# A change to a kernel

A Trainium2 kernel in raw Bass. Each change is traced through the code before it is run; then its result is given, and at the end why.

## The inputs

The reference program's inputs, by name, type and shape:

~~~text
x: float32 [16, 256, 256]
ctx_1024: float32 [16, 256, 256]
L0_attn_w_attn: float32 [768, 256]
L0_attn_w_proj: float32 [256, 256]
L0_xattn_W_diff: float32 [256, 256]
L0_xattn_b_diff: float32 [256]
L0_xattn_ln_g: float32 [256]
L0_xattn_ln_b: float32 [256]
L0_xattn_W1: float32 [1024, 256]
L0_xattn_b1: float32 [1024]
L0_xattn_W2: float32 [256, 1024]
L0_xattn_b2: float32 [256]
L0_ffn_w_router: float32 [256]
L0_ffn_W_qkv: float32 [768, 256]
L0_ffn_W_out: float32 [256, 256]
L0_ffn_g1: float32 [256]
L0_ffn_g2: float32 [256]
L0_ffn_W1: float32 [682, 256]
L0_ffn_W2: float32 [682, 256]
L0_ffn_W3: float32 [256, 682]
~~~

## The kernel

This version passes the check below. Parts that the changes do not touch are left out, as marked.

~~~python
from contextlib import ExitStack
import numpy as np
import concourse.bass as bass
from concourse import mybir
F32 = mybir.dt.float32
F32R = mybir.dt.float32r
BF16 = mybir.dt.bfloat16
ALU = mybir.AluOpType
ACT = mybir.ActivationFunctionType
AX = mybir.AxisListType
B, T, D = 16, 256, 256
P = 128
TT = T // P
DC = D // P
NH, HD = 16, 16
R = 128
MLP = 1024
FF = 682
# ... lines 19 to 26 left out
for _name, _n in (("ident", P), ("tri_ones", P), ("head_block", P),
                  ("tie_mask", TT * T), ("iota", 1), ("iota_row", P), ("even", 1), ("odd", 1),
# ... lines 29 to 34 left out
a_done+ b_up_1+ b_gelu_0+ a_normed b_mean b_glo_2+ a_kept+ c_dput+ c_xo+ b_ghi_0+ b_up_2+ c_h2tp+ b_down_0+
a_proj+ b_gelu_1+ b_glo_3+ b_ghi_1+ c_h2put+ a_yhi+ b_normed c_gate_0+ a_tlo b_gelu_2+ b_o+ b_up_3+ b_down_1+
# ... lines 37 to 39 left out
c_scat+ b_vq c_ylo+ c_normed a_kout a_k c_sbc c_done+ c_rscore a_rstd b_diff a_val b_log c_rank b_dtp a_vput
# ... lines 41 to 43 left out
b_fnormed a_state a_scput_4 c_etp_0 a_score_0 c_w1 c_w7 c_max_3 c_etput_0 b_hlo c_etput_1 c_exp_2 c_score_1
# ... lines 45 to 54 left out
        self.sem, self.per_row = sem, per_row
    def __call__(self, b, k=None):
        return self.sem, b * self.per_row + (self.per_row if k is None else k)
def first(b):
    return isinstance(b, int) and b == 0
# ... lines 60 to 74 left out
def decoder(nc, x, ctx_in, ctx_t, consts, vec_bc, vec_cols, w_a, w_proj, w_diff, w_1, w_2, w_cqk, w_cv, w_out, w_gu, w_3, out):
    ctx = ExitStack()
    with ctx:
# ... lines 78 to 95 left out
        wa = pair("w_attn", [P, DC, 3 * D])
        wp = pair("w_proj", [P, DC, D])
        wd = sb("w_diff", [P, DC, D])
        w1 = pair("w_mlp1", [P, DC, MLP])
        w2 = pair("w_mlp2", [P, MLP // P, D])
        wcv = sb("w_ffn_v", [P, DC, D])
        wo = sb("w_ffn_out", [P, DC, D])
        wgu = pair("w_ffn_gu", [P, DC, 2 * FF])
# ... lines 104 to 107 left out
        a_tr = pair("a_tr", [P, DC, T])
# ... lines 109 to 115 left out
        qT = sb("qT", [P, DC, T])
        qM = sb("qT_by_parity", [P, DC, TT, 2, P])
        kT = sb("kT", [P, DC, T])
# ... lines 119 to 130 left out
        b_s0 = pair("b_s0", [P, 512])
# ... lines 132 to 154 left out
        before = sb("before", [P, 3 * T], BF16)
        sel_t = sb("select_by_rank", [P, T], F32R)
# ... lines 157 to 159 left out
        c_hs = pair("c_hs", [P, DC, R])
# ... lines 161 to 183 left out
        bank = [ctx.enter_context(nc.psum_tensor(f"bank{n}", [P, 512], F32)) for n in range(8)]
        a0, a1, a2, b0, b1, c0, c1, c2 = bank
        A_SCORES = (a0, a1, a2, b1)
        loads = [
            *[(w_a[:, k, :], 3 * D, (wa[0][:, k, :], wa[1][:, k, :])) for k in range(DC)],
            (w_proj, DC * D, tuple(w[:, :, :].rearrange("p k n -> p (k n)") for w in wp)),
            *[(w_1[:, k, :], MLP, (w1[0][:, k, :], w1[1][:, k, :]), ln_g_col[:, k:k + 1]) for k in range(DC)],
            *[(w_2[:, 4 * k:4 * k + 4, :].rearrange("p k n -> p (k n)"), 4 * D,
               tuple(w[:, 4 * k:4 * k + 4, :].rearrange("p k n -> p (k n)") for w in w2)) for k in range(2)],
            *[(w_gu[:, k, h * FF:(h + 1) * FF], FF, tuple(w[:, k, h * FF:(h + 1) * FF] for w in wgu),
# ... lines 194 to 205 left out
        a_tp, a_thi, a_tlo, a_qk, a_qout, a_kout, a_phi, a_mask = (
            sig("a_tp"), sig("a_thi"), sig("a_tlo"), sig("a_qk", 2), sig("a_qout", 2), sig("a_kout", 2),
# ... lines 208 to 211 left out
        a_score, a_scput, a_att, a_y, a_yhi, a_ylo, a_proj, a_done = (
            sig("a_score", TT), sig("a_scput", 8), sig("a_att", TT), sig("a_y"), sig("a_yhi"), sig("a_ylo"),
            sig("a_proj"), sig("a_done"))
# ... lines 215 to 223 left out
        b_fmean, b_frstd, b_fnormed, b_fb2, b_htp, b_hhi, b_hlo = (
            sig("b_fmean", 2 * TT), sig("b_frstd", 2), sig("b_fnormed", TT), sig("b_fb2"), sig("b_htp"),
            sig("b_hhi"), sig("b_hlo"))
        b_up, b_gelu, b_ghi, b_glo, b_down = sig("b_up", 4), sig("b_gelu", 8), sig("b_ghi", 4), sig("b_glo", 4), sig("b_down", 4)
# ... lines 228 to 238 left out
        c_o, c_xo, c_h2put, c_h2rms, c_h2tp, c_h2hi, c_h2lo = (
            sig("c_o"), sig("c_xo"), sig("c_h2put", 2), sig("c_h2rms", 4), sig("c_h2tp"), sig("c_h2hi"), sig("c_h2lo"))
        c_gu, c_tanh, c_gate, c_gtp, c_gthi, c_gtlo, c_ff, c_y, c_yhi, c_ylo, c_scat, c_done = (
            sig("c_gu", 3), sig("c_tanh", 2), sig("c_gate", 4), sig("c_gtp", 2), sig("c_gthi", 2), sig("c_gtlo", 2),
            sig("c_ff"), sig("c_y"), sig("c_yhi"), sig("c_ylo"), sig("c_scat"), sig("c_done"))
# ... lines 244 to 256 left out
        GATE = ((c1, c2, 0, 3 * P), (c0, c1, 3 * P, FF - 3 * P))
        G_BANK = (c2, c0)
# ... lines 259 to 310 left out
        def _(pool):
            nc.gpsimd.memset(ones_bf[:, :], 1.0).then_inc(ones_set.sem, 1)
            pool.wait_ge(const_in.sem, 16)
            add_bc = lambda out_, in_, vec: nc.gpsimd.tensor_tensor(
                out_, in_, vec.unsqueeze(1).broadcast_to([P, TT, D]), ALU.add)
            def power(b, source, in_, eps, out_, done):
                pool.wait_ge(*source(b))
                pool.sem_inc(passed.sem, 1)
                nc.gpsimd.tensor_scalar(out_, in_, eps, None, ALU.add).then_inc(done.sem, 1)
                pool.wait_ge(*done(b, 1))
                nc.gpsimd.tensor_tensor(out_, out_, C["minus_half"][:, 0:out_.shape[1]], ALU.pow).then_inc(done.sem, 1)
            def a_rstd_(b):
                power(b, a_mean, a_mv[:, :, 1], LN_EPS, a_rs[:, :], a_rstd)
            def a_kept_(b):
                if not first(b):
# ... lines 326 to 330 left out
            def low(out_, full, high, done):
                nc.gpsimd.tensor_tensor(out_, full, high.bitcast(F32), ALU.subtract).then_inc(done.sem, 1)
            def a_ylo_(b):
                pool.wait_ge(*a_yhi(b))
                low(flat(a_tr[1][:, :, :]), flat(a_norm[:, :, :]), flat(a_tr[0][:, :, :]), a_ylo)
            def b_rstd_(b):
                power(b, b_mean, b_mv[:, :, 1], LN_EPS, b_rs[:, :], b_rstd)
            def b_kept_(b):
                pool.wait_ge(*a_done(b))
                if not first(b):
# ... lines 341 to 344 left out
            def b_qb_(b):
                pool.wait_ge(*b_normed(b))
                if not first(b):
# ... lines 348 to 356 left out
            def c_rstd_(b):
                if first(b):
# ... lines 359 to 365 left out
            def c_rms1_(b):
# ... lines 367 to 374 left out
                if not first(b):
                    pool.wait_ge(*c_sels(b - 1))
                nc.gpsimd.tensor_tensor(c_r1[:, :], c_ms[:, :], C["minus_half"], ALU.pow).then_inc(c_rms1.sem, 1)
            def c_h2rms_(b):
                pool.wait_ge(*c_h2put(b))
# ... lines 380 to 391 left out
        def _(act_e):
            act_in = nc.scalar.activation
            def copy(out_, in_, done, scale=1.0):
                act_in(out_, in_, ACT.Copy, scale=scale).then_inc(done.sem, 1)
# ... lines 396 to 411 left out
            def a_thi_(b):
                act_e.wait_ge(*a_tp(b))
                if not first(b):
                    act_e.wait_ge(*a_proj(b - 1))
                copy(flat(a_tr[0][:, :, :]), a0[:, :], a_thi)
            def a_qout_(b):
                act_e.wait_ge(*a_qk(b, 1))
                act_in(a_e0[:, :], a1[:, :], ACT.Exp).then_inc(a_qout.sem, 1)
                act_in(flat(qT[:, :, :]), a1[:, :], ACT.Relu).then_inc(a_qout.sem, 1)
            def a_kout_(b):
                act_e.wait_ge(*a_qk(b))
# ... lines 423 to 430 left out
            def a_kput_(b):
                act_e.wait_ge(*a_ktp(b))
                copy(k_tok[:, :], a1[:, 0:D], a_kput)
            def a_mask_(b):
                act_e.wait_ge(*a_phi(b))
                for m, mask in enumerate(("even", "odd")):
# ... lines 437 to 440 left out
            def a_yhi_(b):
                act_e.wait_ge(*a_y(b))
                copy(a_tr[0][:, :, :], a_norm[:, :, :], a_yhi)
            def b_vput_(b):
                act_e.wait_ge(*b_v(b))
                copy(vp[:, :, 0:D], b1[:, :].rearrange("p (t d) -> p t d", t=TT), b_vput)
# ... lines 447 to 449 left out
            def b_tanhk_(b):
                act_e.wait_ge(*ctx_in_s(b))
                if not first(b):
# ... lines 453 to 455 left out
            def b_tanhq_(b):
                act_e.wait_ge(*b_normed(b))
                if not first(b):
# ... lines 459 to 464 left out
            def b_dput_(b):
                act_e.wait_ge(*b_pairtp(b, 1))
                act_e.wait_ge(*b_ratio(b))
                copy(flat(prob[:, TT:2 * TT, :]), b0[:, :], b_pairput)
            def b_rput_(b):
                act_e.wait_ge(*b_pairtp(b))
                copy(flat(prob[:, 0:TT, :]), b1[:, :], b_pairput)
            def b_sexp_(b):
                act_e.wait_ge(*b_sid(b))
                act_in(flat(b_f1[:, :, :]), b0[:, :], ACT.Exp, scale=-1.0 / D ** 0.5).then_inc(b_sexp.sem, 1)
            def b_hhi_(b):
                act_e.wait_ge(*b_htp(b))
                copy(b_s0[0][:, :], b0[:, :], b_hhi)
            def gelu(j):
                def step(b):
                    act_e.wait_ge(*b_up(b, j + 1))
                    if j >= 2:
                        act_e.wait_ge(*b_glo(b, j - 1))
                    for n in range(2):
                        f = 2 * j + n
                        act_in(prob[:, 2 * (j % 2) + n, :], b0[:, n * T:(n + 1) * T], ACT.Gelu,
# ... lines 486 to 497 left out
            def c_qkput_(b):
                act_e.wait_ge(*c_qk(b))
                copy(flat(cq[:, :, :]), c2[:, 0:2 * R], c_qkput)
                for m, mask in enumerate(("even", "odd")):
                    copy(ck[:, :, m, :], c2[:, 2 * R:4 * R].rearrange("p (c r) -> p c r", c=DC), c_qkput, C[mask])
# ... lines 503 to 506 left out
            def c_exp_(g):
                def step(b):
# ... lines 509 to 511 left out
                    if g == 0 and not first(b):
                        act_e.wait_ge(*c_dinv(b - 1))
                    for j, (c, m) in enumerate(((0, 0), (0, 1), (1, 0), (1, 1))):
                        n, head = 4 * g + j, c * NH // DC + 2 * g + m
                        act_in(c_e[g % 2][:, j * R:(j + 1) * R], (c1, c2)[g % 2][:, j * R:(j + 1) * R], ACT.Exp,
# ... lines 517 to 527 left out
            def c_dput_(b):
                act_e.wait_ge(*c_dtp(b))
                copy(c_rden[:, :], c2[:, 0:D], c_dput)
            def c_h2put_(b):
                act_e.wait_ge(*c_xo(b))
                copy(c_h2[:, :], c2[:, 0:D], c_h2put)
                act_in(flat(c_hT[:, :, :]), c2[:, 0:D], ACT.Square, scale=1.0 / D ** 0.5, accum_out=c_sq2[:, :]) \
                    .then_inc(c_h2put.sem, 1)
            def c_h2hi_(b):
                act_e.wait_ge(*c_h2tp(b))
                copy(flat(c_hs[0][:, :, :]), c0[:, 0:D], c_h2hi)
            def c_yhi_(b):
                act_e.wait_ge(*c_y(b))
                copy(flat(c_hs[0][:, :, :]), c_h2[:, :], c_yhi)
            def c_tanh_(j):
                def step(b):
                    gate_bank, _, _, n = GATE[j]
                    act_e.wait_ge(*c_gu(b, j + 1))
# ... lines 546 to 562 left out
        def _(dve):
# ... lines 564 to 574 left out
            def low(out_, full, high, done):
                tt(out_, full, high.bitcast(F32), ALU.subtract).then_inc(done.sem, 1)
# ... lines 577 to 588 left out
            def a_mean_(b):
                dve.wait_ge(*x_in(b))
                if not first(b):
                    dve.wait_ge(*a_normed(b - 1))
                statistics(b, xin, a_st, a_mv, a_mean)
            def a_normed_(b):
                if not first(b):
# ... lines 596 to 598 left out
            def a_tlo_(b):
                dve.wait_ge(*a_thi(b))
                low(flat(a_tr[1][:, :, :]), a0[:, :], flat(a_tr[0][:, :, :]), a_tlo)
            def phi(out_, e, done):
                stt(out_, e, 1.0, out_, ALU.min, ALU.add).then_inc(done.sem, 1)
# ... lines 604 to 613 left out
            def a_csum_(b):
                dve.wait_ge(*a_phi(b))
                for c in range(DC):
                    nc.vector.tensor_tensor_scan(a_e1[:, c * T:(c + 1) * T], kT[:, c, :], kT[:, c, :], 0.0, ALU.add,
# ... lines 618 to 639 left out
            def a_done_(b):
                dve.wait_ge(*a_proj(b))
                dve.wait_ge(*a_kept(b))
                tt(flat(x1[:, :, :]), flat(x1[:, :, :]), a1[:, :], ALU.add).then_inc(a_done.sem, 1)
            def b_mean_(b):
                dve.wait_ge(*a_done(b))
                if first(b):
                    dve.wait_ge(vec_in.sem, 48)
                    dve.wait_ge(b1_fold.sem, DC)
                    tt(b1p[:, :], b0[:, 0:MLP // P], b1_col, ALU.add).then_inc(b1_ready.sem, 1)
                if not first(b):
                    dve.wait_ge(*b_normed(b - 1))
                statistics(b, x1, b_st, b_mv, b_mean)
            def b_normed_(b):
                if not first(b):
# ... lines 655 to 669 left out
            def b_vq_(b):
                dve.wait_ge(*b_vput(b))
                dve.wait_ge(*b_qb(b))
                tt(flat(qb[:, :, :]), b1[:, :], flat(qb[:, :, :]), ALU.add).then_inc(b_vq.sem, 1)
            def b_diff_(b):
                dve.wait_ge(*b_pnorm(b))
                if not first(b):
# ... lines 677 to 682 left out
            def b_fput_(b):
                dve.wait_ge(*b_vq(b))
                for t, bk in enumerate((b1, b0)):
                    dve.wait_ge(*b_fd(b, t + 1))
                    nc.vector.reciprocal(b_z[:, t:t + 1], bk[:, D:D + 1]).then_inc(b_zinv.sem, 1)
                    dve.wait_ge(*b_zinv(b, t + 1))
                    stt(b_f0[:, t, :], bk[:, 0:D], b_z[:, t:t + 1], qb[:, t, :], ALU.mult, ALU.add) \
# ... lines 690 to 695 left out
            def b_hlo_(b):
                dve.wait_ge(*b_hhi(b))
                low(b_s0[1][:, :], b0[:, :], b_s0[0][:, :], b_hlo)
# ... lines 699 to 704 left out
            def b_o_(b):
                dve.wait_ge(*b_down(b))
                dve.wait_ge(*b_fb2(b))
                tt(flat(b_f0[:, :, :]), b1[:, :], flat(qb[:, :, :]), ALU.add).then_inc(b_o.sem, 1)
# ... lines 709 to 723 left out
            def c_mean_(b):
                dve.wait_ge(*b_done(b))
                if first(b):
# ... lines 727 to 731 left out
            def c_normed_(b):
                if not first(b):
# ... lines 734 to 743 left out
            def c_before_(b):
                dve.wait_ge(*c_sbc(b))
                earlier, later = tie_mask[:, 0, :], tie_mask[:, 1, :]
                for out_, s, t, mask, op in ((before[:, 0:T], slice(0, T), 0, earlier, ALU.is_le),
                                             (before[:, 2 * T:3 * T], slice(0, T), 1, later, ALU.is_lt),
                                             (before[:, T:T + P], slice(0, P), 0, later[:, P:T], ALU.is_lt),
                                             (before[:, T + P:2 * T], slice(P, T), 1, earlier[:, 0:P], ALU.is_le)):
                    stt(out_, c0[:, s], c_sc[:, t:t + 1], mask, op, ALU.mult).then_inc(c_before.sem, 1)
            def c_sel_(b):
                dve.wait_ge(*c_rank(b))
                nc.vector.tensor_copy(c_rk[:, :], c1[:, T:T + TT]).then_inc(c_rkput.sem, 1)
# ... lines 755 to 759 left out
            def c_selu_(b):
                dve.wait_ge(*c_rkput(b))
                if not first(b):
                    dve.wait_ge(*c_scat(b - 1))
                ts(sel_t[:, :], c1[:, 0:T], C["iota"], None, ALU.is_equal).then_inc(c_selu.sem, 1)
                for t in range(TT):
                    ts(sel[:, t, :], C["iota_row"], c_rk[:, t:t + 1], None, ALU.is_equal).then_inc(c_selu.sem, 1)
                ts(c_ns[:, :], c_rk[:, :], R - 0.5, None, ALU.is_gt).then_inc(c_nsel.sem, 1)
            def c_ob_(b):
                dve.wait_ge(*c_nsel(b))
                if not first(b):
                    dve.wait_ge(*out_done(b - 1))
                for t in range(TT):
                    stt(ob[:, t, :], c_norm[:, t, :], c_ns[:, t:t + 1], x2[:, t, :], ALU.mult, ALU.add) \
                        .then_inc(c_ob.sem, 1)
            def c_max_(g):
                def step(b):
                    dve.wait_ge(*c_score(b, g // 2 + 1))
                    nc.vector.tensor_reduce(c_nmax[:, 4 * g:4 * g + 4], heads((c1, c2)[g % 2][:, :]), axis=AX.X,
                                            op=ALU.max, negate=True).then_inc(c_max.sem, 1)
                return step
            def c_dinv_(b):
                dve.wait_ge(*c_exp(b))
                nc.vector.reciprocal(c_rd[:, :], c_den[:, :]).then_inc(c_dinv.sem, 1)
            def c_o_(b):
                dve.wait_ge(*c_att(b))
                dve.wait_ge(*c_dput(b))
                tt(flat(c_hT[:, :, :]), c1[:, 0:D], c_rden[:, :], ALU.mult).then_inc(c_o.sem, 1)
            def c_h2lo_(b):
                dve.wait_ge(*c_h2hi(b))
                low(flat(c_hs[1][:, :, :]), c0[:, 0:D], flat(c_hs[0][:, :, :]), c_h2lo)
            def c_gate_(j):
                def step(b):
                    gate_bank, up_bank, at, n = GATE[j]
                    half = c_e[j][:, 0:n]
                    dve.wait_ge(*c_tanh(b, j + 1))
                    stt(half, half, 1.0, gate_bank[:, 0:n], ALU.add, ALU.mult).then_inc(c_gate.sem, 1)
                    dve.wait_ge(*c_gate(b, 2 * j + 1))
                    if j:
                        dve.wait_ge(*c_gu(b))
                    else:
                        dve.wait_ge(*c_h2rms(b))
                    stt(act[:, at:at + n], half, c_r2q[:, 0:1], up_bank[:, 0:n], ALU.mult, ALU.mult) \
                        .then_inc(c_gate.sem, 1)
                return step
            def c_gtlo_(j):
                def step(b):
                    dve.wait_ge(*c_gthi(b, j + 1))
                    low(flat(act_t[1][:, 3 * j:3 * j + 3, :]), G_BANK[j][:, 0:3 * P],
                        flat(act_t[0][:, 3 * j:3 * j + 3, :]), c_gtlo)
                return step
            def c_y_(b):
                dve.wait_ge(*c_ff(b))
                dve.wait_ge(*c_h2put(b))
                tt(c_h2[:, :], c1[:, 0:D], c_h2[:, :], ALU.add).then_inc(c_y.sem, 1)
            def c_ylo_(b):
                dve.wait_ge(*c_yhi(b))
                low(flat(c_hs[1][:, :, :]), c_h2[:, :], flat(c_hs[0][:, :, :]), c_ylo)
            def c_done_(b):
                dve.wait_ge(*c_scat(b))
                dve.wait_ge(*c_ob(b))
                tt(flat(ob[:, :, :]), flat(ob[:, :, :]), c2[:, :], ALU.add).then_inc(c_done.sem, 1)
            for buf in (*vM, *cv):
                nc.vector.memset(buf[:], 0.0).then_inc(v_zero.sem, 1)
            nc.vector.memset(vp[:, :, D:D + 1], -1.0).then_inc(v_zero.sem, 1)
            dve.wait_ge(v_zero.sem, 5)
            dve.wait_ge(const_in.sem, 16)
            nc.vector.tensor_copy(ident_bf[:, :], ident).then_inc(v_zero.sem, 1)
            tt(mask_bf[:, :], tri, ident, ALU.subtract).then_inc(v_zero.sem, 1)
            dve.wait_ge(v_zero.sem, 7)
            ts(mask_bf[:, :], mask_bf[:, :], NEG, None, ALU.mult).then_inc(v_zero.sem, 1)
            rounds(dve, named(a_mean_, a_normed_, a_tlo_, a_phi_q_, a_phi_k_, a_sput_, a_csum_, a_kq_, a_dinv_, a_y_,
                              a_done_, b_mean_, b_normed_, b_pnorm_, b_vq_, b_diff_, b_ratio_, b_fput_,
                              b_fmean_, b_fnormed_, b_hlo_, b_o_,
                              b_omean_, b_onormed_, b_done_, c_mean_, c_normed_, c_rscore_, c_before_,
                              c_sel_, c_selu_, c_ob_, c_dinv_, c_o_, c_h2lo_, c_y_, c_ylo_, c_done_)
                   | {f"a_scput_{g}": a_scput_(g) for g in range(8)}
                   | {f"b_glo_{j}": gelu_lo(j) for j in range(4)} | {f"c_max_{g}": c_max_(g) for g in range(4)}
                   | {f"c_gate_{j}": c_gate_(j) for j in range(2)} | {f"c_gtlo_{j}": c_gtlo_(j) for j in range(2)},
                   split_weights)
        @block.tensor
# ... lines 841 to 846 stand in the diff
                        last = mm(out_, lhs(p, k), rhs(q, k), start=a == 0 and k == 0, stop=a == 2 and k == n - 1)
                return last
            def transposes(bank_, src, n_out, n_in):
                for o in range(n_out):
                    for i in range(n_in):
                        at = (o * n_in + i) * P
                        last = nc.tensor.transpose(bank_[:, at:at + P], src[:, i, o * P:(o + 1) * P], ident)
                return last
            def weights(b, n):
                if first(b):
                    pe.wait_ge(raw_lo.sem, n)
            def a_tp_(b):
                if not first(b):
                    pe.wait_ge(*a_y(b - 1))
                pe.wait_ge(*a_normed(b))
                transposes(a0, a_norm, DC, TT).then_inc(a_tp.sem, 1)
            def by_features(which, bk):
                for m in range(DC):
                    last = split_product(bk[:, m * T:(m + 1) * T],
                                         lambda p, k: wa[p][:, k, which * D + m * P:which * D + (m + 1) * P],
                                         lambda p, k: a_tr[p][:, k, :], DC)
                return last
# ... lines 869 to 878 stand in the diff
                weights(b, LOADS_A)
                pe.wait_ge(*a_thi(b))
                pe.wait_ge(*a_tlo(b))
                for t in range(TT):
                    last = split_product(a0[:, t * D:(t + 1) * D], lambda p, k: a_tr[p][:, k, t * P:(t + 1) * P],
                                         lambda p, k: wa[p][:, k, 2 * D:3 * D], DC)
                last.then_inc(a_val.sem, 1)
            def a_ktp_(b):
                pe.wait_ge(*a_phi(b))
                pe.wait_ge(*a_qout(b))
                transposes(a1, kT, 1, DC).then_inc(a_ktp.sem, 1)
            def a_state_(b):
                pe.wait_ge(*a_kput(b))
                pe.wait_ge(*a_vput(b))
                pe.wait_ge(*a_kout(b))
                for c in range(DC):
                    cs = slice(c * P, (c + 1) * P)
                    last = mm(a2[:, cs], k_tok[:, cs], v0[:, cs], start=True, stop=True)
                last.then_inc(a_state.sem, 1)
            def a_den_(b):
                pe.wait_ge(*a_kq(b))
                pe.wait_ge(*a_vput(b))
                for c in range(DC):
                    last = mm(a0[:, c * T:(c + 1) * T], C["head_block"], a_e0[:, c * T:(c + 1) * T], start=True, stop=True)
                last.then_inc(a_den.sem, 1)
            GROUP = ((0, 0), (0, 1), (1, 0), (1, 1))
            def a_score_(t):
                def step(b):
                    if t == 0:
                        pe.wait_ge(*a_mask(b))
                        pe.wait_ge(*a_dput(b))
                        pe.wait_ge(*a_kput(b))
                        pe.wait_ge(*a_sput(b))
                        if not first(b):
                            pe.wait_ge(*b_fput(b - 1))
                    else:
                        pe.wait_ge(*a_scput(b, 4))
                    for c in range(DC):
                        for n in range(4):
                            r = 32 * n
                            last = mm(A_SCORES[n][:, 2 * c * P:2 * (c + 1) * P], kT[r:r + 32, c, t * P:(t + 1) * P],
                                       qM[r:r + 32, c, t, :, :].rearrange("p m q -> p (m q)"), start=True, stop=True)
                    last.then_inc(a_score.sem, 1)
                return step
            def a_att_(t):
                def step(b):
                    if t == 0:
                        pe.wait_ge(*a_vput(b))
                        pe.wait_ge(*a_scput(b, 5))
                    else:
                        for c in range(DC):
                            mm(a0[:, c * T + P:(c + 1) * T], state[:, c * P:(c + 1) * P], qT[:, c, P:2 * P],
                               start=c == 0, stop=False, skip_group_check=True)
                        pe.wait_ge(*a_scput(b))
                    for j, (c, m) in enumerate(GROUP):
                        for n in range(4):
                            r = 32 * n
                            last = mm(a0[r:r + 32, c * T + t * P:c * T + (t + 1) * P],
                                       vM[m][:, t, c * P + r:c * P + r + 32],
                                       A_MASKED[t][n][:, j * P:(j + 1) * P], start=t == 0 and m == 0,
                                       stop=m == 1, skip_group_check=True)
                    last.then_inc(a_att.sem, 1)
# ... lines 941 to 951 stand in the diff
                    n = next(upcoming)
                    if n in FOLD:
                        pe.wait_ge(vec_in.sem, 48)
                        pe.wait_ge(raw_in[n % NRAW].sem, 16 * (n // NRAW + 1))
                        for f in range(MLP // P):
                            last = mm(b0[:, f:f + 1], raw[:, n % NRAW, f * P:(f + 1) * P],
                                      ln_b_col[:, FOLD[n]:FOLD[n] + 1], start=FOLD[n] == 0 and f == 0,
                                      stop=FOLD[n] == DC - 1, skip_group_check=True)
                        last.then_inc(b1_fold.sem, 1)
            def b_v_(b):
                pe.wait_ge(*ctx_t_in(b))
                if first(b):
                    pe.wait_ge(wd_in.sem, 16)
                    pe.wait_ge(*a_scput(b))
                else:
                    pe.wait_ge(*b_o(b - 1))
                for t in range(TT):
                    for k in range(DC):
                        last = mm(b1[:, t * D:(t + 1) * D], b_f1[:, k, t * P:(t + 1) * P], wd[:, k, :], start=k == 0,
                                  stop=k == DC - 1)
                last.then_inc(b_v.sem, 1)
            def b_dtp_(b):
                pe.wait_ge(*b_diff(b))
                if first(b):
                    pe.wait_ge(b1_ready.sem, 1)
                else:
                    pe.wait_ge(*b_gelu(b - 1))
                transposes(b0, b_f0, DC, TT).then_inc(b_pairtp.sem, 1)
            def b_rtp_(b):
                pe.wait_ge(*b_ratio(b))
                pe.wait_ge(*b_vq(b))
                transposes(b1, b_f1, DC, TT).then_inc(b_pairtp.sem, 1)
            def b_sid_(b):
                pe.wait_ge(*b_pairput(b))
                for m in range(TT):
                    for k in range(DC):
                        last = mm(b0[:, m * T:(m + 1) * T], prob[:, k, m * P:(m + 1) * P], prob[:, TT + k, :],
                                  start=k == 0, stop=k == DC - 1)
                last.then_inc(b_sid.sem, 1)
            def b_fd_(b):
                pe.wait_ge(*b_sexp(b))
                for t, bk in enumerate((b1, b0)):
                    for m in range(TT):
                        last = mm(bk[:, 0:D + 1], b_f1[:, m, t * P:(t + 1) * P], vp[:, m, 0:D + 1], start=m == 0,
                                  stop=m == TT - 1)
                    last.then_inc(b_fd.sem, 1)
            def b_htp_(b):
                pe.wait_ge(*b_fnormed(b))
                transposes(b0, prob, DC, TT).then_inc(b_htp.sem, 1)
            def mlp_up(j):
                def step(b):
# ... lines 1003 to 1016 stand in the diff
                    part = (b_s2, b_s1)[j % 2]
                    if j == 0:
# ... lines 1019 to 1032 stand in the diff
                pe.wait_ge(*c_rscore(b))
                if not first(b):
                    pe.wait_ge(*c_gtlo(b - 1))
                for t in range(TT):
                    last = nc.tensor.transpose(c0[:, t * P:(t + 1) * P], c_sc[:, t:t + 1].broadcast_to([P, P]), ident)
                last.then_inc(c_sbc.sem, 1)
            def c_rank_(b):
                pe.wait_ge(*c_before(b))
                if not first(b):
                    pe.wait_ge(*c_y(b - 1))
                pieces = ((slice(0, T), slice(0, T)), (slice(0, T), slice(2 * T, 3 * T)), (slice(0, P), slice(T, T + P)),
                          (slice(P, T), slice(T + P, 2 * T)))
                for n, (tokens, s) in enumerate(pieces):
                    mm(c1[:, tokens], ones_bf[:, :], before[:, s], start=n == 0, stop=n == 3, skip_group_check=True)
                for t, starts in enumerate(((0, 2 * T, T), (P, 2 * T + P, T + P))):
                    for n, at in enumerate(starts):
                        last = mm(c1[:, T + t:T + t + 1], before[:, at:at + P], ones_bf[:, 0:1], start=False,
                                  stop=n == 2, skip_group_check=True)
                last.then_inc(c_rank.sem, 1)
            def c_ht_(b):
                pe.wait_ge(*c_sels(b))
                for c in range(DC):
                    for t in range(TT):
                        last = mm(c0[:, c * R:(c + 1) * R], c_norm[:, t, c * P:(c + 1) * P], sel_s[:, t, :],
                                  start=t == 0, stop=t == TT - 1)
                last.then_inc(c_ht.sem, 1)
            def c_qk_(b):
                pe.wait_ge(*c_hput(b))
                if first(b):
                    pe.wait_ge(w_scaled.sem, 3 * DC)
                else:
                    pe.wait_ge(*c_done(b - 1))
                for m in range(2 * DC):
                    for k in range(DC):
                        last = mm(c2[:, m * R:(m + 1) * R], wcqk[:, k, m * P:(m + 1) * P], c_hT[:, k, :],
                                  start=k == 0, stop=k == DC - 1)
                last.then_inc(c_qk.sem, 1)
            def c_v_(b):
                pe.wait_ge(*c_hput(b))
                if first(b):
                    pe.wait_ge(w_scaled.sem, 3 * DC)
                for k in range(DC):
                    last = mm(c0[:, 0:D], c_hT[:, k, :], wcv[:, k, :], start=k == 0, stop=k == DC - 1)
                last.then_inc(c_v.sem, 1)
            def c_score_(p):
                def step(b):
                    if p == 0:
                        pe.wait_ge(*c_qkput(b))
                        pe.wait_ge(*c_selu(b))
                    else:
                        pe.wait_ge(*c_exp(b, 8))
                    for bk in (c1, c2):
                        mm(heads(bk[:, :]), ident_bf[:, :], mask_bf[:, :].unsqueeze(1).broadcast_to([P, 4, P]),
                           start=True, stop=False, skip_group_check=True)
                    for c in range(DC):
                        for n, bk in ((2 * p, c1), (2 * p + 1, c2)):
                            r = 32 * n
                            last = mm(bk[:, 2 * c * R:2 * (c + 1) * R], cq[r:r + 32, c, :],
                                      ck[r:r + 32, c, :, :].rearrange("p m k -> p (m k)"), start=False, stop=True,
                                      skip_group_check=True)
                    last.then_inc(c_score.sem, 1)
                return step
            def c_etp_(g):
                def step(b):
                    pe.wait_ge(*c_exp(b, 4 * g + 4))
                    if g == 0:
                        pe.wait_ge(*c_vput(b))
                    else:
                        pe.wait_ge(*c_etput(b, g))
                    for j in range(4):
                        last = nc.tensor.transpose(c0[:, j * R:(j + 1) * R], c_e[g % 2][:, j * R:(j + 1) * R], ident)
                    last.then_inc(c_etp.sem, 1)
                return step
            def c_att_(b):
                pe.wait_ge(*c_etput(b))
                for j, (c, m) in enumerate(GROUP):
                    for n in range(4):
                        r = 32 * n
                        last = mm(c1[r:r + 32, c * R:(c + 1) * R], cv[m][:, c * P + r:c * P + r + 32],
                                  c_et[n][:, j * R:(j + 1) * R], start=j == 0, stop=m == 1, skip_group_check=True)
                last.then_inc(c_att.sem, 1)
            def c_dtp_(b):
                pe.wait_ge(*c_dbc(b))
                for c in range(DC):
                    last = nc.tensor.transpose(c2[:, c * R:(c + 1) * R], c_rden[:, c * P:(c + 1) * P], ident)
                last.then_inc(c_dtp.sem, 1)
            def c_xo_(b):
                pe.wait_ge(*c_selu(b))
                pe.wait_ge(*c_dput(b))
                for t in range(TT):
                    mm(c2[:, 0:D], sel[:, t, :], c_norm[:, t, :], start=t == 0, stop=False, skip_group_check=True)
                pe.wait_ge(*c_o(b))
                if first(b):
                    pe.wait_ge(w_plain.sem, 32)
                for k in range(DC):
                    last = mm(c2[:, 0:D], c_hT[:, k, :], wo[:, k, :], start=False, stop=k == DC - 1,
                              skip_group_check=True)
                last.then_inc(c_xo.sem, 1)
            def c_h2tp_(b):
                pe.wait_ge(*c_h2put(b, 1))
# ... lines 1133 to 1138 stand in the diff
                                     lambda p, k: wgu[p][:, k, which * FF + at:which * FF + at + n], DC)
# ... lines 1140 to 1149 stand in the diff
                pe.wait_ge(*c_gate(b, 1))
                gate_product(c1, 1, 1).then_inc(c_gu.sem, 1)
            def c_gtp_(j):
                def step(b):
                    pe.wait_ge(*c_gate(b, 2 * j + 2))
                    for f in range(3):
                        at = (3 * j + f) * P
                        last = nc.tensor.transpose(G_BANK[j][:, f * R:(f + 1) * R], act[:, at:at + P], ident)
                    last.then_inc(c_gtp.sem, 1)
                return step
# ... lines 1160 to 1169 stand in the diff
                    if j:
                        last.then_inc(c_ff.sem, 1)
# ... lines 1172 to 1182 stand in the diff
            pe.wait_ge(v_zero.sem, 8)
            rounds(pe, named(a_tp_, a_q_, a_k_, a_val_, a_ktp_, a_state_, a_den_, a_proj_, b_v_, b_dtp_, b_rtp_, b_sid_, b_fd_, b_htp_, c_sbc_, c_rank_, c_ht_, c_qk_, c_v_, c_att_, c_dtp_, c_xo_, c_h2tp_, c_scat_, c_gu_0_,
                             c_gu_1_, c_gu_2_)
                   | {f"a_score_{t}": a_score_(t) for t in range(TT)} | {f"a_att_{t}": a_att_(t) for t in range(TT)}
                   | {f"b_up_{j}": mlp_up(j) for j in range(4)} | {f"b_down_{j}": mlp_down(j) for j in range(4)}
                   | {f"c_score_{g}": c_score_(g) for g in range(2)} | {f"c_etp_{g}": c_etp_(g) for g in range(4)}
                   | {f"c_gtp_{j}": c_gtp_(j) for j in range(2)} | {f"c_ff_{j}": c_ff_(j) for j in range(2)},
                   fold_bias)
def constants():
    p = np.arange(P)
    t = np.arange(T)
    c = np.zeros((P, NCONST), np.float32)
    c[:, CONST["ident"]] = p[:, None] == p[None]
    c[:, CONST["tri_ones"]] = p[:, None] <= p[None]
    c[:, CONST["head_block"]] = p[:, None] // HD == p[None] // HD
    c[:, CONST["tie_mask"]] = np.concatenate([p[:, None] < t[None], P + p[:, None] > t[None]], 1)
    c[:, CONST["iota"]] = p[:, None]
    c[:, CONST["iota_row"]] = p[None]
    even = (p // HD % 2 == 0).astype(np.float32)[:, None]
    c[:, CONST["even"]], c[:, CONST["odd"]] = even, 1 - even
    c[:, CONST["minus_half"]] = -0.5
    c[:, CONST["den_eps"]] = DEN_EPS
    return c
def kernel(**inputs):
    import concourse.bacc as bacc
    from concourse.bass_utils import run_bass_kernel_spmd
    a = {k: np.asarray(v) for k, v in inputs.items()}
    def by_input(w, n_in):
        return np.ascontiguousarray(w.T.reshape(n_in, P, w.shape[0]).transpose(1, 0, 2))
    def column(v):
        return v.reshape(-1, P).T
    w3 = np.zeros((D, FFP), np.float32)
    w3[:, :FF] = a["L0_ffn_W3"]
    gu = np.concatenate([a["L0_ffn_W1"], a["L0_ffn_W2"]], 0)
    by_row = [a[f"L0_{n}"] for n in ("xattn_ln_g", "xattn_ln_b", "xattn_b2", "xattn_b_diff", "ffn_w_router")]
    by_col = [a[f"L0_{n}"] for n in ("xattn_ln_g", "xattn_ln_b", "ffn_g1", "ffn_g2", "xattn_b1")]
    arrays = {
        "x": a["x"].reshape(B * T, D),
        "ctx": a["ctx_1024"].reshape(B * T, D),
        "ctx_t": np.ascontiguousarray(a["ctx_1024"].transpose(0, 2, 1)).reshape(B * D, T),
        "consts": constants(),
        "vec_bc": np.ascontiguousarray(np.broadcast_to(np.stack(by_row)[None], (P, 5, D))),
        "vec_cols": np.ascontiguousarray(np.concatenate([column(v) for v in by_col], 1)),
        "w_a": by_input(a["L0_attn_w_attn"], DC),
        "w_proj": by_input(a["L0_attn_w_proj"], DC).reshape(P, -1),
        "w_diff": by_input(a["L0_xattn_W_diff"], DC),
        "w_1": by_input(a["L0_xattn_W1"], DC),
        "w_2": by_input(a["L0_xattn_W2"], MLP // P),
        "w_cqk": by_input(a["L0_ffn_W_qkv"][:2 * D], DC),
        "w_cv": by_input(a["L0_ffn_W_qkv"][2 * D:], DC),
        "w_out": by_input(a["L0_ffn_W_out"], DC),
        "w_gu": by_input(gu, DC),
        "w_3": by_input(w3, FFP // P),
    }
    nc = bacc.Bacc("TRN2", target_bir_lowering=False, num_devices=1)
    args = [nc.dram_tensor(f"in_{k}", v.shape, F32, kind="ExternalInput").ap() for k, v in arrays.items()]
    out = nc.dram_tensor("out_0", (B * T, D), F32, kind="ExternalOutput").ap()
    decoder(nc, *args, out)
    r = run_bass_kernel_spmd(nc, [{f"in_{k}": v for k, v in arrays.items()}], core_ids=[0])
    return r.results[0]["out_0"].reshape(B, T, D)
~~~

## The check

Each version is built for the chip and then run in the instruction-level simulator with its race detector on. The run must end, and the outputs must be finite and agree with the reference within bounds. A version can fail by a data race, a semaphore race, a deadlock, NaN or inf, wrong values, a read of memory that it has not written, or a refusal by the build. The simulator fills memory that was never written with NaN and refuses most reads of bytes that still belong to an earlier tile.

## Change 1, to the kernel above

~~~diff
--- before.py
+++ after.py
@@ -841,6 +841,15 @@
         def _(pe):
             mm = nc.tensor.matmul
             PASSES = ((0, 0), (0, 1), (1, 0))
+            HIGH_LEFT, LOW_LEFT = ((0, 0), (0, 1)), ((1, 0),)
+            HIGH_RIGHT, LOW_RIGHT = ((0, 0), (1, 0)), ((0, 1),)
+            def some_passes(passes, outs, lhs, rhs, n, begin=False, end=False):
+                for a, (p, q) in enumerate(passes):
+                    for o, out_ in enumerate(outs):
+                        for k in range(n):
+                            last = mm(out_, lhs(o, p, k), rhs(o, q, k), start=begin and a == 0 and o == 0 and k == 0,
+                                      stop=end and a == len(passes) - 1 and k == n - 1, skip_group_check=True)
+                return last
             def split_product(out_, lhs, rhs, n):
                 for a, (p, q) in enumerate(PASSES):
                     for k in range(n):
@@ -869,10 +878,13 @@
             def a_q_(b):
                 weights(b, LOADS_A)
                 pe.wait_ge(*a_thi(b))
+                if not first(b):
+                    pe.wait_ge(*a_done(b - 1))
+                args = ([a1[:, m * T:(m + 1) * T] for m in range(DC)], lambda m, p, k: wa[p][:, k, m * P:(m + 1) * P],
+                        lambda m, p, k: a_tr[p][:, k, :], DC)
+                some_passes(HIGH_RIGHT, *args, begin=True)
                 pe.wait_ge(*a_tlo(b))
-                if not first(b):
-                    pe.wait_ge(*a_done(b - 1))
-                by_features(0, a1).then_inc(a_qk.sem, 1)
+                some_passes(LOW_RIGHT, *args, end=True).then_inc(a_qk.sem, 1)
             def a_k_(b):
                 by_features(1, a2).then_inc(a_qk.sem, 1)
             def a_val_(b):
@@ -941,11 +953,11 @@
                 return step
             def a_proj_(b):
                 pe.wait_ge(*a_yhi(b))
+                args = ([a1[:, t * D:(t + 1) * D] for t in range(TT)],
+                        lambda t, p, k: a_tr[p][:, k, t * P:(t + 1) * P], lambda t, p, k: wp[p][:, k, :], DC)
+                some_passes(HIGH_LEFT, *args, begin=True)
                 pe.wait_ge(*a_ylo(b))
-                for t in range(TT):
-                    last = split_product(a1[:, t * D:(t + 1) * D], lambda p, k: a_tr[p][:, k, t * P:(t + 1) * P],
-                                         lambda p, k: wp[p][:, k, :], DC)
-                last.then_inc(a_proj.sem, 1)
+                some_passes(LOW_LEFT, *args, end=True).then_inc(a_proj.sem, 1)
             upcoming = iter(range(len(loads)))
             def fold_bias(count):
                 for _ in range(count):
@@ -1003,14 +1015,15 @@
                     if j == 0:
                         weights(b, LOADS_A + LOADS_B)
                         pe.wait_ge(*b_hhi(b))
-                        pe.wait_ge(*b_hlo(b))
                     else:
                         pe.wait_ge(*b_gelu(b, 2 * j))
-                    for n in range(2):
-                        f = 2 * j + n
-                        last = split_product(b0[:, n * T:(n + 1) * T], lambda p, k: w1[p][:, k, f * P:(f + 1) * P],
-                                             lambda p, k: b_s0[p][:, k * T:(k + 1) * T], DC)
-                    last.then_inc(b_up.sem, 1)
+                    args = ([b0[:, n * T:(n + 1) * T] for n in range(2)],
+                            lambda n, p, k: w1[p][:, k, (2 * j + n) * P:(2 * j + n + 1) * P],
+                            lambda n, p, k: b_s0[p][:, k * T:(k + 1) * T], DC)
+                    some_passes(HIGH_RIGHT, *args, begin=True)
+                    if j == 0:
+                        pe.wait_ge(*b_hlo(b))
+                    some_passes(LOW_RIGHT, *args, end=True).then_inc(b_up.sem, 1)
                 return step
             def mlp_down(j):
                 def step(b):
@@ -1019,14 +1032,13 @@
                         pe.wait_ge(*b_fput(b))
                         if not final(b):
                             pe.wait_ge(*a_scput(b + 1))
+                    args = ([b1[:, t * D:(t + 1) * D] for t in range(TT)],
+                            lambda t, p, n: part[p][:, n * T + t * P:n * T + (t + 1) * P],
+                            lambda t, p, n: w2[p][:, 2 * j + n, :], 2)
                     pe.wait_ge(*b_ghi(b, j + 1))
+                    some_passes(HIGH_LEFT, *args, begin=j == 0)
                     pe.wait_ge(*b_glo(b, j + 1))
-                    for t in range(TT):
-                        for a, (p, q) in enumerate(PASSES):
-                            for n in range(2):
-                                last = mm(b1[:, t * D:(t + 1) * D], part[p][:, n * T + t * P:n * T + (t + 1) * P],
-                                          w2[q][:, 2 * j + n, :], start=j == 0 and t == 0 and a == 0 and n == 0,
-                                          stop=j == 3 and a == 2 and n == 1, skip_group_check=True)
+                    last = some_passes(LOW_LEFT, *args, end=j == 3)
                     last.then_inc(b_down.sem, 1)
                 return step
             def c_sbc_(b):
@@ -1133,6 +1145,9 @@
                 for c in range(DC):
                     last = nc.tensor.transpose(c0[:, c * R:(c + 1) * R], c_h2[:, c * P:(c + 1) * P], ident)
                 last.then_inc(c_h2tp.sem, 1)
+            GATE_ARGS = [(bk[:, 0:GATE[0][3]], lambda p, k: c_hs[p][:, k, :],
+                          lambda p, k, w=w: wgu[p][:, k, w * FF + GATE[0][2]:w * FF + GATE[0][2] + GATE[0][3]])
+                         for w, bk in enumerate((c1, c2))]
             def gate_product(bk, which, j):
                 at, n = GATE[j][2:]
                 return split_product(bk[:, 0:n], lambda p, k: c_hs[p][:, k, :],
@@ -1140,10 +1155,17 @@
             def c_gu_0_(b):
                 weights(b, len(loads))
                 pe.wait_ge(*c_h2hi(b))
+                pe.wait_ge(*c_h2put(b))
+                for a, (p, q) in enumerate(HIGH_LEFT):
+                    for bk, lhs, rhs in GATE_ARGS:
+                        for k in range(DC):
+                            mm(bk, lhs(p, k), rhs(q, k), start=a == 0 and k == 0, stop=False, skip_group_check=True)
                 pe.wait_ge(*c_h2lo(b))
-                pe.wait_ge(*c_h2put(b))
-                gate_product(c1, 0, 0)
-                gate_product(c2, 1, 0).then_inc(c_gu.sem, 1)
+                for p, q in LOW_LEFT:
+                    for bk, lhs, rhs in GATE_ARGS:
+                        for k in range(DC):
+                            last = mm(bk, lhs(p, k), rhs(q, k), start=False, stop=k == DC - 1, skip_group_check=True)
+                last.then_inc(c_gu.sem, 1)
             def c_gu_1_(b):
                 gate_product(c0, 0, 1).then_inc(c_gu.sem, 1)
             def c_gu_2_(b):
@@ -1160,10 +1182,11 @@
             def c_ff_(j):
                 def step(b):
                     pe.wait_ge(*c_gthi(b, j + 1))
-                    pe.wait_ge(*c_gtlo(b, j + 1))
                     if j == 0:
                         pe.wait_ge(*c_gate(b))
-                    for a, (p, q) in enumerate(PASSES):
+                    for a, (p, q) in enumerate(HIGH_LEFT + LOW_LEFT):
+                        if a == 2:
+                            pe.wait_ge(*c_gtlo(b, j + 1))
                         for k in range(3 * j, 3 * j + 3):
                             last = mm(c1[:, 0:D], act_t[p][:, k, :], w3[q][:, k, :], start=j == 0 and a == 0 and k == 0,
                                       stop=j == 1 and a == 2 and k == 5, skip_group_check=True)
@@ -1172,11 +1195,12 @@
                 return step
             def c_scat_(b):
                 pe.wait_ge(*c_yhi(b))
-                pe.wait_ge(*c_ylo(b))
-                for t in range(TT):
-                    for part in range(2):
+                for part in range(2):
+                    if part == 1:
+                        pe.wait_ge(*c_ylo(b))
+                    for t in range(TT):
                         last = mm(c2[:, t * D:(t + 1) * D], sel_t[:, t * P:(t + 1) * P], flat(c_hs[part][:, :, :]),
-                                  start=part == 0, stop=part == 1)
+                                  start=part == 0 and t == 0, stop=part == 1, skip_group_check=True)
                 last.then_inc(c_scat.sem, 1)
             pe.wait_ge(const_in.sem, 16)
             pe.wait_ge(ones_set.sem, 1)
~~~

### Trace

1. The hunks, in order.
- New pass tuples and `some_passes`: one `start` per call, on output 0 only, and `stop` on the last k of the last pass.
- `a_q_`: bank a1, `a_tr`, `wa`. The wait on `a_done(b - 1)` moves up; the wait on `a_tlo` now sits between the passes.
- `a_proj_`: bank a1. The wait on `a_ylo` sits between the passes.
- `mlp_up`: bank b0, `b_s0`, `w1`. The wait on `b_hlo` sits between the passes for j=0.
- `mlp_down`: bank b1. The wait on `b_glo` is moved behind the high passes.
- `c_gu_0_`: banks c1 and c2. The wait on `c_h2lo` is moved, and the loop is interleaved over two banks.
- `c_ff_`: bank c1. The wait on `c_gtlo` is moved to a == 2.
- `c_scat_`: bank c2. The loop order is swapped and there is one `start`.

2. `some_passes` flags. For `a_q_`, the outputs are a1[:, 0:256] and a1[:, 256:512], which is one 2 KiB bank. The first matmul (a=0, o=0, k=0) has `start`, and the Trainium skill's PSUM page says this clears the bits of the whole bank over the quadrants written. Then o=0, k=1 adds. o=1, k=0 finds clear bits and overwrites, and o=1, k=1 adds. Pass a=1 adds on both. The LOW_RIGHT call has begin=False and adds. The last pass ends both halves with `stop`. No second start falls inside the group, so no partial sum is lost.

3. Operand choice. In `a_q_`, the left operand is `wa[p]` and the right is `a_tr[q]`. HIGH_RIGHT gives (0,0) and (1,0), so only `a_tr[0]` is read, and LOW_RIGHT (0,1) reads `a_tr[1]` after the wait on `a_tlo`. The three products equal PASSES. Is `wa[1]` ready early? `weights(b, LOADS_A)` waits on `raw_lo` first, as before. Is a1 free? `a_done(b - 1)` is waited before the first write, and `a_tlo` reads a0, not a1. `a_k_` and `a_val_` read `a_tr[1]`, and `a_val_` has its own wait. `a_k_` relies on an earlier wait whose queue position is in omitted lines; `a_q_` still ends with that wait. This place closes.

4. `a_proj_`. HIGH_LEFT reads `a_tr[0]`, written by `copy(a_tr[0][:, :, :], a_norm[:, :, :], a_yhi)`, and `a_yhi(b)` is waited. LOW_LEFT reads `a_tr[1]` after `a_ylo`. a1 last held scores and `a_att_1` waited on all of `a_scput(b)`. `a_ylo` runs on Pool with `a_norm` and `a_tr` only, so no reader of a1 is left. It closes.

5. `mlp_up`, j=0. Who uses b0 at that moment? `b_htp_` transposes into b0 and increments `b_htp`. ACT runs `copy(b_s0[0][:, :], b0[:, :], b_hhi)`. DVE runs `dve.wait_ge(*b_hhi(b))` and then `low(b_s0[1][:, :], b0[:, :], b_s0[0][:, :], b_hlo)`. So DVE reads all 512 columns of b0, and it starts only once `b_hhi` is up.

6. PE after the change, j=0: `pe.wait_ge(*b_hhi(b))`, then `some_passes(HIGH_RIGHT, *args, begin=True)` with outputs `b0[:, n * T:(n + 1) * T]`. That is 2 passes x 2 outputs x 2 k = 8 matmuls into b0[:, 0:512], the first with `start`, all before `pe.wait_ge(*b_hlo(b))`. Both PE and DVE are released by the same `b_hhi(b)`. The question is whether something else orders the DVE read before the PE write.

7. Test of that. The removed line `pe.wait_ge(*b_hlo(b))` stood directly before the first b0 write and was the direct order between the two. `weights(b, LOADS_A + LOADS_B)` acts only for b=0 and waits on weight splitting, not on `b_hlo`. For b=1 to 15 it is empty. `b_hhi` is incremented by ACT before `b_hlo` may even start, so it proves nothing about the DVE read. A PE step queued between `b_htp` and `b_up_0` could wait on a DVE step queued behind `b_hlo`; the full order list is omitted, so that cannot be excluded from the printed lines. The new code itself waits for `b_hlo` only after the writes, which expects it to be possibly unfinished.

8. Consequence. The matmuls overwrite the transposed values that `b_hlo` still has to subtract from, and TensorE writes the bank that VectorE reads. The Trainium skill's PSUM page says such a same-bank, same-quadrant overlap is a PSUM collision, and that a bank must be guarded by semaphore. For j=1 to 3 the b0 write waits on `b_gelu(b, 2 * j)`, after `b_up` and thus after `b_hlo`, so only j=0 is exposed.

9. `mlp_down`. The high part `part[0]` is waited through `b_ghi(b, j + 1)`, the low part through `b_glo(b, j + 1)`. b1 is started once, at j=0, t=0, a=0, n=0. t=1 overwrites on clear bits. `rhs(o, q, k)` gives `w2[q][:, 2*j + n, :]` as before. The j=0 waits on `b_fput` precede the writes. `gelu_lo` is not printed; the printed `gelu` works from `prob`, and its wait `b_glo(b, j - 1)` is unchanged.

10. `c_gu_0_`. `c_h2lo` reads c0, while the early writes go to c1 and c2. c2 is read by `c_h2put`, whose full count is waited before the writes. c1 was read by `c_o`, which `c_xo_` waited on. Each bank starts once at a=0, k=0. The columns are 0:384, legal in a bank. The `w=w` default binds the loop value, giving `wgu[q][:, k, w*682 : w*682+384]`. No gap here.

11. `c_ff_`. a=0 and a=1 read `act_t[0]` after `c_gthi`; a=2 reads `act_t[1]` after `c_gtlo`. The writes go to c1, and `c_gtlo` reads c2 (j=0) or c0 (j=1). j=0 waits on all of `c_gate`. Start and stop keep their positions.

12. `c_scat_`. part 0 needs `c_yhi`, part 1 needs `c_ylo`, which reads only SBUF. c2 was read by `c_gtlo` for j=0, already waited in `c_ff_0`. One start at part 0, t=0 clears the bank; t=1 overwrites, and part 1 adds on both. Values are kept.

13. Weighing. Every moved wait except one guards SBUF bytes or a bank other than the written one. In `mlp_up` j=0 the high passes write b0 while `b_hlo` may read it, with no printed line between them. The forecast is a data race on bank b0, met before any wrong value is compared; the remaining doubt is an indirect order in the omitted schedule.

Verdict before the run: it fails with a data race (chance of passing: 8 in 100).

### Result

The version failed with a data race.

~~~text
PsumBankConflict: PSUM bank conflict (core 0): PE WRITE(bank3) and the earlier DVE READ(bank3) both use PSUM bank 3, partitions 0-31, and nothing orders them: the earlier instruction is DVE instruction #89 and engine PE is only synchronized with DVE instructions through #87.
Prior Instruction I-1500 : DVE TensorTensor wait:S[b_hhi]>=1 out=[dt.float32r@b_s0_lo_set:[[512, 128], [1, 512]]] in=[dt.float32@bank3_set:[[512, 128], [1, 512]], dt.float32@b_s0_hi_set:[[512, 128], [1, 512]]] op=AluOpType.subtract  update:S[b_hlo]++1
Current Instruction I-2855 :  PE Matmult wait:S[b_hhi]>=1 out=[dt.float32@bank3_set:[[512, 128], [1, 256]]] in=[dt.float32r@b_s0_hi_set:[[512, 128], [1, 256]], dt.float32r@w_mlp1_hi_set:[[2048, 128], [1, 128]]] start_tensor_calc=True stop_tensor_calc=False tile_size=(128, 128) tile_position=(0, 0) 
~~~

## Trying a fix

Steps 5 to 8 found this fault: bank3 is b0, I-1500 is the `b_hlo` subtraction (DVE #89), I-2855 the first `mlp_up` matmul, with PE synchronized through DVE #87 only. The repair must wait for `b_hlo(b)` before that write; only this moved wait is restored.

~~~diff
--- before.py
+++ after.py
@@ -1016,4 +1016,5 @@
                         weights(b, LOADS_A + LOADS_B)
                         pe.wait_ge(*b_hhi(b))
+                        pe.wait_ge(*b_hlo(b))
                     else:
                         pe.wait_ge(*b_gelu(b, 2 * j))
@@ -1022,6 +1023,4 @@
                             lambda n, p, k: b_s0[p][:, k * T:(k + 1) * T], DC)
                     some_passes(HIGH_RIGHT, *args, begin=True)
-                    if j == 0:
-                        pe.wait_ge(*b_hlo(b))
                     some_passes(LOW_RIGHT, *args, end=True).then_inc(b_up.sem, 1)
                 return step
~~~

The count of `b_hlo(b)` arrives only when DVE has finished reading b0, so PE cannot start the bank before that. The wait stood at this position in the passing kernel, so it should bring no deadlock. The remaining risk is a hidden second fault in the other moved waits; steps 3, 4 and 9 to 12 find their written banks free, which leaves mainly the omitted lines in doubt. Chance of passing: 92 in 100.

The patched version passed the check.

The pass confirms that waiting for `b_hlo(b)` before the first b0 write cures the race, and the check met no second fault in the other hunks, none of which was tested alone; the patched version was not run on a chip. The patch gives up the overlap of the `b_hlo` subtraction with the high matmuls at j=0, so the split into two calls in `mlp_up` no longer has a wait between its parts.

## Why change 1 failed

The deciding rule, from the Trainium skill's PSUM page, is that a TensorE write and a VectorE read of one bank and quadrant need an order. An overlap raises `PSUM_COLLISION` and spoils the read, and the matmul could also overwrite values still to be subtracted. Before the change, `pe.wait_ge(*b_hlo(b))` marked the end of the last read as well as the low half's readiness.

The trace in hindsight. The forecast was right. Steps 5 to 7 decided it, and the count of 8 matmuls in step 6 holds.

Step 9 is false in "the printed `gelu` works from `prob`": its `act_in` reads b0 and writes `prob`.

Step 13 is false in "Every moved wait except one guards SBUF bytes or a bank other than the written one": the moved `a_done(b - 1)` guards a1 and `c_h2put(b)` guards c2, both written next. They stay before those writes, in the patched version too.

Step 7 left open an indirect order through the left-out schedule; the message settles that none exists for this pair. Step 3 on `a_k_` and step 9 on `gelu_lo` rested on left-out lines; the pass of the patched version shows that the check finds no fault there.

To carry over. When a wait is moved behind matmuls that write a PSUM bank, check whether those matmuls need the output of the step it waits for, and also whether that step still accesses the bank in a quadrant they write. If it does, something else must order it before them.
